# A change to a kernel

A Trainium2 kernel in raw Bass. Each change is traced through the code before it is run; then its result is given, and at the end why.

## The inputs

The reference program's inputs, by name, type and shape:

~~~text
x: float32 [8, 256, 512]
ctx_2048: float32 [8, 256, 512]
L0_attn_Wq: float32 [512, 2048]
L0_attn_Wk: float32 [512, 512]
L0_attn_Wv: float32 [512, 512]
L0_attn_Wo: float32 [2048, 512]
L0_attn_bo: float32 [512]
L0_xattn_ssm_kernel: float32 [32, 512]
L0_xattn_D: float32 [32]
L0_ffn_w_gate_up: float32 [4096, 512]
L0_ffn_w_proj: float32 [512, 2048]
~~~

## The kernel

This version passes the check below. Parts that the changes do not touch are left out, as marked.

~~~python
from contextlib import ExitStack
import concourse.bass as bass
import numpy as np
from concourse import mybir
F32 = mybir.dt.float32
F16 = mybir.dt.float16
BF16 = mybir.dt.bfloat16
I32 = mybir.dt.int32
ALU = mybir.AluOpType
ACT = mybir.ActivationFunctionType
AX_X = mybir.AxisListType.X
ABSMAX = bass.bass_isa.ReduceOp.absmax
P = 128
B, S, D = 8, 256, 512
TT = S // P
DB = D // P
NH, NG, DH = 32, 8, 64
REP = NH // NG
# ... lines 19 to 21 left out
CAUSAL = S + P
HM, HD = 32, 8
ND = HD // 2 + 1
WRAP = HD + ND - 1
LB = D // P
HID = 4 * D
HB = HID // P
GROUP = 64
WQT = (2 * HID * D + D * HID) // (P * 512) // B
GUT = 2 * HID // P // B
LN_EPS = 1e-5
# ... lines 33 to 39 left out
def decoder_layer(nc, x, ctx_pairs, wq, wk, wv, wo, bo, kern, dcoef, w_gu, w_p, rope_cos, rope_sin, dist, ident, head_rows, out):
    x2_d = nc.dram_tensor("x2_scratch", (B * S, D), F32).ap()
    kpad_d = nc.dram_tensor("kernel_padded", (HM, P + D), F32).ap()
    guq_d = nc.dram_tensor("gate_up_ternary", (2 * HID, D), BF16).ap()
    pq_d = nc.dram_tensor("proj_ternary", (D, HID), BF16).ap()
    x_t = x.rearrange("b (i p) d -> b p i d", p=P)
    x2_t = x2_d.rearrange("(b i p) d -> b p i d", i=TT, p=P)
# ... lines 47 to 51 left out
    with ExitStack() as stack:
        def sem(name):
            return stack.enter_context(nc.semaphore(name))
        def sb_in(where):
            return lambda name, shape, dt=F32: where.enter_context(nc.sbuf_tensor(name, shape, dt))
        sb = sb_in(stack)
        bank = stack.enter_context(nc.psum_tensor("bank", [P, 8, 512], F32))
        ident_s = sb("ident_s", [P, P])
        ln_stats = sb("ln_stats", [P, TT, 6])
# ... lines 61 to 80 stand in the diff
            sin_k = sb1("sin_k", [P, S])
            dist_s = sb1("dist_s", [P, CAUSAL])
            bo_s = sb1("bo_s", [P, D])
            head_rows_s = sb1("head_rows_s", [P, 2])
            rsum = sb1("rsum", [P, 2 * S])
            rinv = sb1("rinv", [P, 2 * S // SQ])
            ctx32 = sb1("ctx32", [P, 2, 2, S])
            wffn = sb1("wffn", [P, WQT, 512])
            w_bf = sb1("w_bf", [P, WQT, 512], BF16)
            gsum = sb1("gsum", [P, WQT, 512 // GROUP])
            gscale = sb1("gscale", [P, WQT, 512 // GROUP], BF16)
            gthr = sb1("gthr", [P, WQT, 512 // GROUP])
            ghalf = sb1("ghalf", [P, WQT, 512 // GROUP])
            wmax = sb1("wmax", [P, 4])
            wtop = sb1("wtop", [P, 4])
            wpow = sb1("wpow", [P, 4])
            winv = sb1("winv", [P, 4])
            wscale = sb1("wscale", [P, 4])
            undo_q = sb1("undo_q", [P, 1])
            undo_k = sb1("undo_k", [P, 1])
            undo_o = sb1("undo_o", [P, 1])
            dcol = sb1("dcol", [HM, 1])
# ... lines 103 to 118 stand in the diff
                stage = sb3("stage", [P, LB, S])
                h3_hi = sb3("h3_hi", [P, 2, DB, S], F16)
# ... lines 121 to 127 stand in the diff
                rms = sb3("rms", [P, S // SQ])
                rmsT = sb3("rmsT", [P, S])
                hn_hi = sb3("hn_hi", [P, HB, S], F16)
                hn_lo = sb3("hn_lo", [P, HB, S], F16)
                ones = sb3("ones", [P, P])
        wq_raw = region_a[:].rearrange("p (k n) -> p k n", k=DB)
        wo_raw = region_b[:].rearrange("p (k n) -> p k n", k=CB)
        wk_raw = region_c[:, 0:DB * KV].rearrange("p (k n) -> p k n", k=DB)
        wv_raw = region_c[:, DB * KV:2 * DB * KV].rearrange("p (k n) -> p k n", k=DB)
# ... lines 137 to 140 left out
        ctx_hi = region_b[:, 4096:6144].bitcast(F16).rearrange("p (c s) -> p c s", c=CB)
        ctx_lo = region_b[:, 6144:8192].bitcast(F16).rearrange("p (c s) -> p c s", c=CB)
        sc = region_c[:].rearrange("p (n h c) -> p n h c", n=3, h=REP)
        kpad = w_bf[0:HM].rearrange("p t n -> p (t n)").bitcast(F32)[:, 0:P + D]
        wffn_q = wffn[:].bitcast(BF16)
        W_ORDER = [(wk_raw, NH * DH, KV, w_hi, w_lo), (wv_raw, NH * DH + KV, KV, w_hi, w_lo),
                   (wq_raw, 0, NH * DH, w_hi, w_lo), (wo_raw, 0, D, wo_hi, wo_lo)]
# ... lines 148 to 163 left out
        ln_step = sem("ln_step")
        var_done = sem("var_done")
        rstd_done = sem("rstd_done")
        ln_done = sem("ln_done")
        t_filled = sem("t_filled")
# ... lines 169 to 171 left out
        v_filled = sem("v_filled")
# ... lines 173 to 193 left out
        x2_ready = sem("x2_ready")
        x2_stored = sem("x2_stored")
        w_rounded = sem("w_rounded")
        gsum_done = sem("gsum_done")
        gstep = sem("gstep")
        split_done = sem("split_done")
        sign_done = sem("sign_done")
# ... lines 201 to 207 stand in the diff
        h2_done = sem("h2_done")
        t2_filled = sem("t2_filled")
        qT_done = sem("qT_done")
        toep_in = [sem(f"toep_in{p}") for p in range(2)]
        kv_ready = sem("kv_ready")
        y_filled = sem("y_filled")
        y_free = sem("y_free")
# ... lines 215 to 219 left out
        h3_done = sem("h3_done")
# ... lines 221 to 235 left out
        hn_lo_done = sem("hn_lo_done")
        down_filled = sem("down_filled")
# ... lines 238 to 240 left out
        QUANT_STORES = 16 * (1 + WQT - GUT)
# ... lines 242 to 246 left out
        def wait_apart(eng, signal, value):
            eng.wait_ge(signal, value)
            eng.sem_inc(passed, 1)
        block = stack.enter_context(nc.Block())
        @block.sync
        def _(sp):
            def load_x(b):
                sp.dma_start(xin[:], x_t[b]).then_inc(xin_in, 16)
            def load_residual(b):
                sp.dma_start(xres[:], x_t[b]).then_inc(xres_in, 16)
            def load_ffn(b):
                sp.dma_start(wffn[:, 0:GUT, :], gu_t[b]).then_inc(wffn_in, 16)
                sp.dma_start(wffn[:, GUT:WQT, :].rearrange("p a (c d) -> p (a c) d", d=S), p_t[b]).then_inc(wffn_in, 16)
            def store_ffn(b):
                sp.wait_ge(quant_done, WQT * (b + 1))
                sp.dma_start(guq_t[b], wffn_q[:, 0:GUT, 0:512]).then_inc(quant_stored, 16)
                for t in range(WQT - GUT):
                    sp.dma_start(pq_t[b, :, 2 * t:2 * t + 2, :],
                                 wffn_q[:, GUT + t, 0:512].rearrange("p (c d) -> p c d", d=S)).then_inc(quant_stored, 16)
            def store_x2(b):
                sp.wait_ge(x2_ready, TT * (b + 1))
                sp.dma_start(x2_t[b], xres[:]).then_inc(x2_stored, 16)
            sp.dma_start(ident_s[:], ident).then_inc(consts_in, 16)
            load_x(0)
# ... lines 271 to 277 left out
            sp.dma_start(head_rows_s[:], head_rows).then_inc(consts_in, 16)
            sp.dma_start(wo_raw, wo.rearrange("(k p) n -> p k n", p=P)).then_inc(w_in[I_O], 16)
            sp.dma_start(kpad[:, P:P + D], kern).then_inc(kern_in, 16)
            sp.dma_start(dcol[:], dcoef.rearrange("(h a) -> h a", a=1)).then_inc(kern_in, 16)
            load_residual(0)
            sp.wait_ge(kpad_step, 2)
# ... lines 284 to 310 stand in the diff
            with sp.Fori(0, HM // 2 - 1) as hp:
                for p in range(2):
                    sp.wait_ge(y_filled, 2 * hp + p + 1)
                    load_head(2 * hp + p + 2, p)
            with sp.Fori(0, B) as b:
                sp.wait_ge(y_done, TT * (b + 1))
                sp.dma_start(out_t[b], x2r[:, bass.ds(TT * b, TT), :]).then_inc(out_stored, 16)
            sp.wait_ge(out_stored, 16 * B)
        @block.tensor
        def _(pe):
            def split_product(dst, pairs, first, last):
                n = len(pairs)
                for k, ((lh, ll), (rh, rl)) in enumerate(pairs):
                    pe.matmul(dst, lh, rh, start=first and k == 0, stop=False)
                    pe.matmul(dst, lh, rl, start=False, stop=False)
                    mm = pe.matmul(dst, ll, rh, start=False, stop=last and k == n - 1)
                return mm
            def turn(b, i):
                pe.wait_ge(ln_done, TT * b + i + 1)
                for k in range(DB):
                    mm = pe.transpose(bank[:, i, k * P:(k + 1) * P], xin[:, i, k * P:(k + 1) * P], ident_s[:])
                mm.then_inc(t_filled, 1)
            def feature_tile(dst, col):
                return split_product(dst, [((w_hi[:, k, col:col + P], w_lo[:, k, col:col + P]), (hT_hi[:, k, :], hT_lo[:, k, :]))
                                           for k in range(DB)], True, True)
            def project_keys(b):
                pe.wait_ge(hT_lo_done, TT * (b + 1))
                for u in range(2):
                    for t in range(2):
                        mm = feature_tile(bank[:, u, t * S:(t + 1) * S], NH * DH + (2 * u + t) * P)
                    mm.then_inc(k_filled, 1)
            def project_queries(b, units):
                for u in units:
# ... lines 344 to 347 left out
                    for t in range(2):
                        mm = feature_tile(bank[:, u % 2, t * S:(t + 1) * S], (2 * u + t) * P)
                    mm.then_inc(q_filled, 1)
            def project_values(b):
                for i in range(TT):
                    pe.wait_ge(q_parts, NG * (b + 1) - 1 + i)
                    mm = split_product(bank[:, i, :],
                                       [((hT_hi[:, k, i * P:(i + 1) * P], hT_lo[:, k, i * P:(i + 1) * P]),
                                         (w_hi[:, k, NH * DH + KV:], w_lo[:, k, NH * DH + KV:])) for k in range(DB)],
                                       True, True)
                    mm.then_inc(v_filled, 1)
            def scores(b, g):
# ... lines 360 to 365 left out
                for h in range(REP):
                    q = qT1[:, REP * (g // 2) + h, :]
                    pe.matmul(bank[:, 2 + h, 0:S], kz[:, g // 2, g % 2, 0:P], q, start=True, stop=True)
                    mm = pe.matmul(bank[:, 2 + h, S:CAUSAL], kz[:, g // 2, g % 2, P:S], q[:, P:S], start=True, stop=True)
                    mm.then_inc(sc_filled, 1)
            def values(b, g):
# ... lines 372 to 375 left out
                for o in range(2):
                    dst = bank[:, 6 + o, :].rearrange("p (h s) -> p h s", h=2)
                    pe.matmul(dst, v1[:, 0, g, :], sc[:, n, o:REP:2, 0:S], start=True, stop=False)
                    mm = pe.matmul(dst[:, :, P:S], v1[:, 1, g, :], sc[:, n, o:REP:2, S:CAUSAL], start=False, stop=True)
                    mm.then_inc(pv_filled, 1)
            def output(b, i):
                if i == 0:
                    pe.wait_ge(ctx_lo_done, NG * (b + 1))
                    pe.wait_ge(pv_free, (NG + 1) * b + NG + 1)
                cols = slice(i * P, (i + 1) * P)
                mm = split_product(bank[:, 6 + i, :],
                                   [((ctx_hi[:, c, cols], ctx_lo[:, c, cols]), (wo_hi[:, c, :], wo_lo[:, c, :]))
                                    for c in range(CB)], True, True)
                mm.then_inc(wo_filled, 1)
            def attend(b, first=False, last=False):
                for step in range(STEPS):
                    if step < NG:
                        scores(b, step)
                    if step < TT and not first:
                        output(b - 1, step)
# ... lines 396 to 413 left out
            project_queries(0, range(NG))
            project_values(0)
            pe.wait_ge(w_lo_done, 4)
            attend(0, first=True)
            with pe.Fori(1, B - 1) as b:
                attend(b)
# ... lines 420 to 443 stand in the diff
                    for k in range(LB):
                        mm = pe.transpose(bank[:, 6 + i, k * P:(k + 1) * P], stage[:, k, i * P:(i + 1) * P], ident_s[:])
                    mm.then_inc(to_filled, 1)
            def turn_h3(b):
                for i in range(TT):
                    pe.wait_ge(h3_done, TT * b + i + 1)
                    for k in range(DB):
                        mm = pe.transpose(bank[:, 6 + i, k * P:(k + 1) * P], hbuf[:, i, k * P:(k + 1) * P], ident_s[:])
                    mm.then_inc(t3_filled, 1)
            def up(b, p, n, guarded):
                if n == 0:
                    pe.wait_ge(h3_lo_done, TT * (b + 1))
                if guarded:
                    pe.wait_ge(hid_done, HB // 2 * b + n - 1)
                for half in range(2):
                    for t in range(2):
                        dst = bank[:, 2 * half + n % 2, t * S:(t + 1) * S]
                        col = half * HID + (2 * n + t) * P
                        for k in range(DB):
                            pe.matmul(dst, guT[:, k, col:col + P], h3_hi[:, p, k, :], start=(k == 0), stop=False)
                            mm = pe.matmul(dst, guT[:, k, col:col + P], h3_lo[:, p, k, :], start=False, stop=(k == DB - 1))
                mm.then_inc(up_filled, 1)
            def sum_squares(b, p, guarded):
                pe.wait_ge(sqsum_done, HB // 2 * (b + 1))
                if guarded:
                    pe.wait_ge(y_done, TT * b)
                for t in range(2):
# ... lines 471 to 483 stand in the diff
                    if n == 1 and not first:
                        sum_squares(b - 1, 1 - p, True)
                    if n == 3 and not last:
                        turn_out(b + 1)
                    if n == 5 and not last:
# ... lines 489 to 497 left out
            with pe.Fori(1, B // 2 - 1) as i:
# ... lines 499 to 505 left out
        def _(act):
            def high(b, i):
                act.wait_ge(t_filled, TT * b + i + 1)
                act.activation(hT_hi[:, :, i * P:(i + 1) * P], bank[:, i, :].rearrange("p (k s) -> p k s", k=DB),
                               ACT.Copy, scale=ACT_SCALE).then_inc(hT_hi_done, 1)
            def project(b):
                for i in range(TT):
                    act.wait_ge(v_filled, TT * b + i + 1)
                    act.activation(v1[:, i, :, 0:DH], bank[:, i, :].rearrange("p (g c) -> p g c", g=NG),
# ... lines 515 to 542 left out
            for n, (raw, col, width, hi, lo) in enumerate(W_ORDER):
                act.wait_ge(wscale_step, 4 * (n + 1))
                act.activation(hi[:, :, col:col + width], raw, ACT.Copy, scale=wscale[:, n:n + 1]).then_inc(w_hi_done, 1)
            for i in range(TT):
                high(0, i)
            act.wait_ge(fills, 2)
            project(0)
# ... lines 550 to 561 stand in the diff
            def stage_out(b):
                act.copy(stage[:].rearrange("p l (h r) -> p l h r", r=HD),
                         outT[:, :, bass.ds(b, 1), :, :].rearrange("p l a h r -> p l (a h) r")).then_inc(staged, 1)
            def high3(b, p):
                for i in range(TT):
                    act.wait_ge(t3_filled, TT * b + i + 1)
                    act.activation(h3_hi[:, p, :, i * P:(i + 1) * P], bank[:, 6 + i, :].rearrange("p (k s) -> p k s", k=DB),
                                   ACT.Copy, scale=ACT_SCALE).then_inc(h3_hi_done, 1)
            def square_of(b, p, n, first):
                act.wait_ge(hid_done, HB // 2 * b + n + 1)
                if n >= 2 or not first:
                    act.wait_ge(sqsum_done, HB // 2 * b + n - 1)
                act.activation(square[:, n % 2], hid[:, p, 2 * n:2 * n + 2, :].rearrange("p a s -> p (a s)"),
# ... lines 575 to 578 left out
            def ffn(b, p, first=False, last=False):
# ... lines 580 to 582 left out
                for n in range(HB // 2):
                    act.wait_ge(up_filled, HB // 2 * b + n + 1)
                    act.activation(silu[:, n % 2], bank[:, n % 2, :], ACT.Silu, scale=1.0 / ACT_SCALE).then_inc(silu_done, 1)
# ... lines 586 to 591 left out
                square_of(b, p, HB // 2 - 1, first)
            act.wait_ge(mix_done, HM + 1)
# ... lines 594 to 597 left out
            with act.Fori(1, B // 2 - 1) as i:
# ... lines 599 to 605 left out
        def _(dve):
            def statistics(src, i, n):
                dve.bn_stats(ln_stats[:, i, :], src).then_inc(ln_step, 1)
                wait_apart(dve, ln_step, 2 * n + 1)
                dve.bn_aggr(ln_mv[:, i, :], ln_stats[:, i, :]).then_inc(ln_step, 1)
            def standardise(dst, src, i, n, done):
                dve.wait_ge(rstd_done, n + 1)
                dve.tensor_scalar(dst, src, ln_mv[:, i, 0:1], ln_rstd[:, i:i + 1], ALU.subtract, ALU.mult).then_inc(done, 1)
            def prepare(b):
                dve.wait_ge(xin_in, 16 * (b + 1))
                for i in range(TT):
                    statistics(xin[:, i, :], i, TT * b + i)
            def prepared(b):
                for i in range(TT):
                    standardise(xin[:, i, :], xin[:, i, :], i, b, ln_done)
            def low(b, i):
                dve.wait_ge(hT_hi_done, TT * b + i + 1)
                dve.scalar_tensor_tensor(hT_lo[:, :, i * P:(i + 1) * P], bank[:, i, :].rearrange("p (k s) -> p k s", k=DB),
                                         ACT_SCALE, hT_hi[:, :, i * P:(i + 1) * P], ALU.mult, ALU.subtract
                                         ).then_inc(hT_lo_done, 1)
            def rotate(n, u, cos, sin, parts_done):
                src = bank[:, u, :].rearrange("p (t s) -> p t s", t=2)
                def table(t, rows):
                    return t[rows].unsqueeze(1).to_broadcast([rows.stop - rows.start, 2, S])
                dve.tensor_tensor(parts[:, n, 0], src, table(cos, slice(0, P)), ALU.mult)
                lower, upper = slice(0, DH), slice(DH, P)
                dve.tensor_tensor(parts[lower, n, 1], src[upper], table(sin, upper), ALU.mult)
                dve.tensor_tensor(parts[upper, n, 1], src[lower], table(sin, lower), ALU.mult).then_inc(parts_done, 1)
            def rotate_keys(b, first=False):
# ... lines 635 to 639 left out
                for u in range(2):
                    dve.wait_ge(k_parts, 2 * b + u + 1)
                    dve.tensor_tensor(parts[:, u, 0], parts[:, u, 0], parts[:, u, 1], ALU.add).then_inc(k_summed, 1)
                for u in range(2):
                    dve.wait_ge(k_summed, 2 * b + u + 1)
                    for v in range(2):
                        last = dve.tensor_scalar(kz[:, 2 * u:2 * u + 2, v, :], parts[:, u, 0], head_rows_s[:, v:v + 1], None, ALU.mult)
# ... lines 647 to 655 left out
            def bias(b, g):
                for h in range(REP):
                    dve.wait_ge(sc_filled, REP * (NG * b + g) + h + 1)
                    last = dve.scalar_tensor_tensor(sc[:, g % 3, h, :], dist_s[:], SLOPES[REP * g + h],
                                                    bank[:, 2 + h, 0:CAUSAL], ALU.mult, ALU.add)
                last.then_inc(biased, 1)
            def normalise(b, g):
                for o in range(2):
                    dve.wait_ge(pv_filled, 2 * (NG * b + g) + o + 1)
                    dve.transpose(rsum[o * DH:(o + 1) * DH], bank[DH:P, 6 + o, :]).then_inc(rsum_turned, 1)
# ... lines 666 to 668 left out
                dve.transpose(rsum[:], rinv[:].unsqueeze(2).to_broadcast([P, 2 * S // SQ, SQ])).then_inc(rsum_done, 1)
                dve.wait_ge(rsum_done, NG * b + g + 1)
                if g >= 2:
                    dve.wait_ge(ctx_lo_done, NG * b + g - 1)
                for o in range(2):
                    rows = slice(o * DH, (o + 1) * DH)
# ... lines 675 to 688 stand in the diff
                for step in range(STEPS):
                    if step < NG:
                        bias(b, step)
                    if step < TT and not first:
                        output(b - 1, step)
                    if step == PREP_AT and not last:
# ... lines 695 to 701 left out
                    if step >= 2:
                        if step == 2 and not first:
                            dve.wait_ge(x2_ready, TT * b)
                        normalise(b, step - 2)
                    if step == GROUPS_AT:
                        dve.wait_ge(w_rounded, b + 1)
                        dve.tensor_reduce(gsum[:], w_bf[:].rearrange("p t (n c) -> p t n c", c=GROUP), AX_X, ALU.add,
# ... lines 709 to 714 left out
            for n, (raw, col, width, hi, lo) in enumerate(W_ORDER):
# ... lines 716 to 723 left out
                one = slice(n, n + 1)
# ... lines 725 to 731 left out
                dve.tensor_scalar(wscale[:, one], winv[:, one], W_TOP, None, ALU.mult).then_inc(wscale_step, 1)
                dve.wait_ge(w_hi_done, n + 1)
                dve.scalar_tensor_tensor(lo[:, :, col:col + width], raw, wscale[:, one], hi[:, :, col:col + width],
                                         ALU.mult, ALU.subtract).then_inc(w_lo_done, 1)
            for dst, n, by in ((undo_q, I_Q, 1.0 / (ACT_SCALE * W_TOP)), (undo_k, I_K, 1.0 / (ACT_SCALE * W_TOP))):
                dve.tensor_scalar(dst[:], wpow[:, n:n + 1], by, None, ALU.mult).then_inc(tables_done, 1)
            dve.tensor_scalar(undo_o[:], wpow[:, I_V:I_V + 1], wpow[:, I_O:I_O + 1], 1.0 / (ACT_SCALE * W_TOP * W_TOP * V_DOWN),
                              ALU.mult, ALU.mult).then_inc(tables_done, 1)
            dve.wait_ge(consts_in, 16 * N_CONST)
            dve.wait_ge(tables_done, 3)
            dve.tensor_scalar(cos_k[:], cos_q[:], undo_k[:], None, ALU.mult).then_inc(tables_done, 1)
            dve.tensor_scalar(sin_k[:], sin_q[:], undo_k[:], None, ALU.mult).then_inc(tables_done, 1)
            dve.wait_ge(tables_done, 5)
            dve.tensor_scalar(cos_q[:], cos_q[:], undo_q[:], None, ALU.mult).then_inc(tables_done, 1)
            dve.tensor_scalar(sin_q[:], sin_q[:], undo_q[:], None, ALU.mult).then_inc(tables_done, 1)
# ... lines 747 to 749 left out
            dve.tensor_tensor(kpad[:, P:P + 1], kpad[:, P:P + 1], dcol[:], ALU.add).then_inc(kpad_step, 1)
            for i in range(TT):
                low(0, i)
            dve.wait_ge(tables_done, 7)
            rotate_keys(0, first=True)
            rotate_queries(0, range(NG))
            dve.sem_inc(pv_free, 1)
            attend(0, first=True)
# ... lines 758 to 777 stand in the diff
                    h = 2 * hp + p
                    dve.wait_ge(y_filled, h + 1)
                    y = bank[:, 4 * p:4 * p + 4, :].rearrange("p l (b n r) -> p (l b) n r", b=B, r=HD)
                    q = qT[:, :, :, bass.ds(h, 1), :].rearrange("p l b a r -> p (l b) (a r)")
                    q_ahead = bass.AP(q.tensor, q.offset, [q.ap[0], [HM * WRAP, LB * B], [1, ND], [1, HD]])
                    dve.wait_ge(mix_done, h + 1)
                    dve.tensor_tensor(prod[:, :, :, 0:ND].rearrange("p c r n -> p c n r"), y[:, :, 0:ND, :], q_ahead, ALU.mult)
                    for n in range(1, ND - 1):
                        for lo_r, hi_r, to in ((0, HD - n, n), (HD - n, HD, 0)):
# ... lines 787 to 793 stand in the diff
                for i in range(TT):
                    tok = x2r[:, bass.ds(TT * b + i, 1), :].rearrange("p a d -> p (a d)")
                    dve.wait_ge(to_filled, TT * b + i + 1)
                    dve.tensor_tensor(tok, bank[:, 6 + i, :], tok, ALU.add).then_inc(x3_done, 1)
                    wait_apart(dve, x3_done, TT * b + i + 1)
                    statistics(tok, i, 2 * B * TT + TT * b + i)
# ... lines 800 to 806 stand in the diff
                    dve.scalar_tensor_tensor(h3_lo[:, p, :, i * P:(i + 1) * P], bank[:, 6 + i, :].rearrange("p (k s) -> p k s", k=DB),
                                             ACT_SCALE, h3_hi[:, p, :, i * P:(i + 1) * P], ALU.mult, ALU.subtract
                                             ).then_inc(h3_lo_done, 1)
            def gated(b, p, n):
                dve.wait_ge(silu_done, HB // 2 * b + n + 1)
                dve.scalar_tensor_tensor(hid[:, p, 2 * n:2 * n + 2, :].rearrange("p a s -> p (a s)"), bank[:, 2 + n % 2, :],
                                         1.0 / ACT_SCALE, silu[:, n % 2], ALU.mult, ALU.mult).then_inc(hid_done, 1)
            def mean_square(b):
                dve.wait_ge(sum_filled, b + 1)
                dve.transpose(sumT[:], bank[:, 4, 0:S]).then_inc(sum_turned, 1)
                wait_apart(dve, sum_turned, b + 1)
                dve.tensor_scalar(mean[:], sumT[:].rearrange("p (n c) -> p n c", c=SQ)[:, :, 0], 1.0 / (HID * ACT_SCALE ** 2),
                                  RMS_EPS / ACT_SCALE ** 2, ALU.mult, ALU.add).then_inc(mean_done, 1)
            def spread_rms(b):
                wait_apart(dve, rms_done, b + 1)
                dve.transpose(rmsT[:], rms[:].unsqueeze(2).to_broadcast([P, S // SQ, SQ])).then_inc(rms_turned, 1)
            def scaled(b, p, q):
                if q == 0:
                    dve.wait_ge(rms_turned, b + 1)
                    dve.wait_ge(square_done, HB // 2 * (b + 1))
                h = hid[:, p, 4 * q:4 * q + 4, :]
                dve.tensor_tensor(h, h, rmsT[:].unsqueeze(1).to_broadcast([P, 4, S]), ALU.mult).then_inc(hn_done, 1)
            def low_hidden(b, p, q):
                dve.wait_ge(hn_hi_done, 4 * b + q + 1)
                rows = slice(4 * q, 4 * q + 4)
                dve.tensor_tensor(hn_lo[:, rows, :], hid[:, p, rows, :], hn_hi[:, rows, :], ALU.subtract).then_inc(hn_lo_done, 1)
            def finish(b):
                for i in range(TT):
                    tok = x2r[:, bass.ds(TT * b + i, 1), :].rearrange("p a d -> p (a d)")
                    dve.wait_ge(down_filled, TT * b + i + 1)
                    dve.scalar_tensor_tensor(tok, bank[:, 4 + i, :], 1.0 / ACT_SCALE, tok, ALU.mult, ALU.add).then_inc(y_done, 1)
            def ffn(b, p, first=False, last=False):
                for n in range(HB // 2):
# ... lines 840 to 856 left out
            dve.wait_ge(mix_done, HM + 1)
# ... lines 858 to 863 left out
            with dve.Fori(1, B // 2 - 1) as i:
# ... lines 865 to 868 left out
            mean_square(B - 1)
            spread_rms(B - 1)
            for q in range(4):
                scaled(B - 1, 1, q)
                low_hidden(B - 1, 1, q)
            finish(B - 1)
# ... lines 875 to 885 stand in the diff
                    pool.tensor_tensor(qT1[:, 2 * u:2 * u + 2, :], parts[:, u % 2, 0], parts[:, u % 2, 1], ALU.add).then_inc(q_ready, 1)
            def mask(b, g):
                wait_apart(pool, exp_done, NG * b + g + 1)
                s = sc[:, g % 3]
                for col in (0, S):
                    last = pool.affine_select(s[:, :, col:col + P], s[:, :, col:col + P], pattern=[[0, REP], [1, P]],
                                              compare_op=ALU.is_ge, fill=0.0, base=0, channel_multiplier=-1)
                last.then_inc(masked, 1)
            def low_ctx(b, g):
                pool.wait_ge(ctx_hi_done, NG * b + g + 1)
                pool.tensor_tensor(ctx_lo[:, 2 * g:2 * g + 2, :], ctx32[:, g % 2], ctx_hi[:, 2 * g:2 * g + 2, :],
                                   ALU.subtract).then_inc(ctx_lo_done, 1)
            def group_scales(b):
                wait_apart(pool, gsum_done, b + 1)
                pool.tensor_scalar(gscale[:], gsum[:], 1.0 / GROUP, 1e-8, ALU.mult, ALU.max).then_inc(gstep, 1)
                wait_apart(pool, gstep, 2 * b + 1)
                pool.tensor_scalar(ghalf[:], gscale[:], 0.5, None, ALU.mult)
                pool.tensor_scalar(gthr[:], gscale[:], 257.0 / 512.0, None, ALU.mult).then_inc(gstep, 1)
# ... lines 904 to 906 left out
            def spread(a, t):
                return a[:, t, :].unsqueeze(2).to_broadcast([P, NS, GROUP])
            def thresholds(b, t):
                w = groups(w_bf[:, t, :])
                pool.tensor_tensor(groups(wffn_q[:, t, 0:512]), w, spread(gthr, t), ALU.add)
                pool.tensor_tensor(groups(wffn_q[:, t, 512:1024]), w, spread(gthr, t), ALU.subtract).then_inc(split_done, 1)
            def ternary(b, t, parts=range(4)):
                base = 3 * (WQT * b + t)
                w, below, above = w_bf[:, t, :], wffn_q[:, t, 0:512], wffn_q[:, t, 512:1024]
                for part in parts:
                    if part == 0:
                        pool.wait_ge(sign_done, WQT * b + t + 1)
                        pool.tensor_tensor(above, above, below, ALU.add).then_inc(quant_step, 1)
                        continue
                    pool.wait_ge(quant_step, base + part)
                    if part == 1:
                        pool.tensor_tensor(groups(above), groups(above), spread(ghalf, t), ALU.mult).then_inc(quant_step, 1)
                    if part == 2:
                        pool.tensor_tensor(below, above, w, ALU.subtract).then_inc(quant_step, 1)
                    if part == 3:
                        pool.tensor_tensor(below, w, below, ALU.add).then_inc(quant_done, 1)
# ... lines 928 to 930 left out
            def attend(b, first=False, last=False):
                for step in range(STEPS):
# ... lines 933 to 936 left out
                    if step == PREP_AT and not last:
                        deviation(b + 1)
# ... lines 939 to 953 left out
            pool.memset(exponent[:], -0.5).then_inc(fills, 1)
            for n in range(4):
                if n == 1:
                    pool.wait_ge(fills, 1)
                    deviation(0)
# ... lines 959 to 961 left out
            pool.memset(v1[:, :, :, DH:P], 1.0).then_inc(fills, 1)
            add_parts(0, range(NG))
            attend(0, first=True)
            with pool.Fori(1, B - 1) as b:
                attend(b)
# ... lines 967 to 975 stand in the diff
                    c = cpair[:, p]
                    ahead = bass.AP(c.tensor, c.offset, [c.ap[0], [WRAP, LB * B], [1, ND], [1, HD]])
                    here = c[:, :, 0:HD].unsqueeze(2).to_broadcast([P, LB * B, ND, HD])
                    pool.tensor_tensor(kv[:, p].rearrange("p c (n r) -> p c n r", r=HD), here, ahead, ALU.mult).then_inc(kv_ready, 1)
            def accumulate(b, p, n):
                wait_apart(pool, square_done, HB // 2 * b + n + 1)
                if n == 0:
                    pool.tensor_copy(sqsum[:, p], square[:, 0]).then_inc(sqsum_done, 1)
                else:
                    pool.wait_ge(sqsum_done, HB // 2 * b + n)
                    pool.tensor_tensor(sqsum[:, p], sqsum[:, p], square[:, n % 2], ALU.add).then_inc(sqsum_done, 1)
            def inverse_rms(b):
                pool.wait_ge(mean_done, b + 1)
                pool.tensor_tensor(rms[:], mean[:], exponent[:].to_broadcast([P, S // SQ]), ALU.pow).then_inc(rms_done, 1)
            def ffn(b, p, first=False, last=False):
                for n in range(HB // 2):
                    accumulate(b, p, n)
# ... lines 993 to 1000 stand in the diff
                ffn(2 * i, 0)
                ffn(2 * i + 1, 1)
            ffn(B - 2, 0)
            ffn(B - 1, 1, last=True)
            inverse_rms(B - 1)
# ... lines 1006 to 1015 left out
    return cos, sin, dist, np.eye(P, dtype=np.float32), rows
def kernel(x, ctx_2048, L0_attn_Wq, L0_attn_Wk, L0_attn_Wv, L0_attn_Wo, L0_attn_bo, L0_xattn_ssm_kernel, L0_xattn_D,
# ... lines 1018 to 1020 left out
    def by_tiles(w, heads):
        w = np.asarray(w)
        return w.reshape(D, KT, 2, heads, DH // 2, 2).transpose(0, 1, 3, 5, 2, 4).reshape(D, -1)
    c = np.asarray(ctx_2048).reshape(B, HM, HD, LB, P).transpose(1, 4, 3, 0, 2)[:, ::-1]
    c = np.concatenate([c, c[..., 0:WRAP - HD]], axis=-1).reshape(HM, P, LB * B, WRAP)
# ... lines 1026 to 1034 left out
    out = nc.dram_tensor("out", (B, S, D), F32, kind="ExternalOutput").ap()
# ... lines 1036 to 1038 left out
~~~

## The check

Each version is built for the chip and then run in the instruction-level simulator with its race detector on. The run must end, and the outputs must be finite and agree with the reference within bounds. A version can fail by a data race, a semaphore race, a deadlock, NaN or inf, wrong values, a read of memory that it has not written, or a refusal by the build. The simulator fills memory that was never written with NaN and refuses most reads of bytes that still belong to an earlier tile.

## Change 1, to the kernel above

~~~diff
--- before.py
+++ after.py
@@ -61,20 +61,24 @@
         ln_mv = sb("ln_mv", [P, TT, 2])
         ln_var = sb("ln_var", [P, TT])
         ln_rstd = sb("ln_rstd", [P, TT])
+        ln2_stats = sb("ln2_stats", [P, B * TT, 6])
+        ln2_mv = sb("ln2_mv", [P, B * TT, 2])
+        ln2_var = sb("ln2_var", [P, B * TT])
+        ln2_rstd = sb("ln2_rstd", [P, B * TT])
         exponent = sb("exponent", [P, 1])
         with ExitStack() as p1:
             sb1 = sb_in(p1)
             w_hi = sb1("w_hi", [P, DB, NH * DH + 2 * KV], F16)
             w_lo = sb1("w_lo", [P, DB, NH * DH + 2 * KV], F16)
+            hT_hi = sb1("hT_hi", [P, DB, S], F16)
+            hT_lo = sb1("hT_lo", [P, DB, S], F16)
+            xin = sb1("xin", [P, TT, D])
             wo_hi = sb1("wo_hi", [P, CB, D], F16)
             wo_lo = sb1("wo_lo", [P, CB, D], F16)
             region_a = sb1("region_a", [P, 8192])
             region_b = sb1("region_b", [P, 8192])
             region_c = sb1("region_c", [P, 3 * REP * CAUSAL])
-            xin = sb1("xin", [P, TT, D])
             xres = sb1("xres", [P, TT, D])
-            hT_hi = sb1("hT_hi", [P, DB, S], F16)
-            hT_lo = sb1("hT_lo", [P, DB, S], F16)
             cos_q = sb1("cos_q", [P, S])
             sin_q = sb1("sin_q", [P, S])
             cos_k = sb1("cos_k", [P, S])
@@ -103,16 +107,16 @@
         with ExitStack() as p2:
             sb2 = sb_in(p2)
             x2r = sb2("x2r", [P, B * TT, D])
+            hbuf = sb2("hbuf", [P, TT, D])
+            toep = sb2("toep", [P, 2, D])
+            cpair = sb2("cpair", [P, 2, LB * B, WRAP])
+            kv = sb2("kv", [P, 2, LB * B, ND * HD])
             outT = sb2("outT", [P, LB, B, HM, HD])
             guT = sb2("guT", [P, DB, 2 * HID], BF16)
             pT = sb2("pT", [P, HB, D], BF16)
-            hbuf = sb2("hbuf", [P, TT, D])
             with ExitStack() as p2a:
                 sb2a = sb_in(p2a)
                 qT = sb2a("qT", [P, LB, B, HM, WRAP])
-                toep = sb2a("toep", [P, 2, D])
-                cpair = sb2a("cpair", [P, 2, LB * B, WRAP])
-                kv = sb2a("kv", [P, 2, LB * B, ND * HD])
                 prod = sb2a("prod", [P, LB * B, HD, HD])
             with ExitStack() as p3:
                 sb3 = sb_in(p3)
@@ -121,7 +125,7 @@
                 h3_lo = sb3("h3_lo", [P, 2, DB, S], F16)
                 silu = sb3("silu", [P, 2, 2 * S])
                 hid = sb3("hid", [P, 2, HB, S])
-                square = sb3("square", [P, 2, 2 * S])
+                square = toep
                 sqsum = sb3("sqsum", [P, 2, 2 * S])
                 sumT = sb3("sumT", [P, S])
                 mean = sb3("mean", [P, S // SQ])
@@ -201,7 +205,6 @@
         quant_step = sem("quant_step")
         quant_done = sem("quant_done")
         quant_stored = sem("quant_stored")
-        phase1_over = sem("phase1_over")
         x2r_in = sem("x2r_in")
         tern_in = sem("tern_in")
         qT_free = sem("qT_free")
@@ -284,27 +287,32 @@
             sp.dma_start(kpad_d, kpad).then_inc(kpad_stored, 16)
             sp.wait_ge(kpad_stored, 16)
             load_ffn(0)
-            with sp.Fori(0, B - 1) as b:
-                sp.wait_ge(t_filled, TT * (b + 1))
-                load_x(b + 1)
-                store_ffn(b)
-                sp.wait_ge(quant_stored, QUANT_STORES * (b + 1))
-                load_ffn(b + 1)
-                store_x2(b)
-                sp.wait_ge(x2_stored, 16 * (b + 1))
-                load_residual(b + 1)
-            store_ffn(B - 1)
-            store_x2(B - 1)
-            sp.wait_ge(quant_stored, QUANT_STORES * B)
-            sp.wait_ge(x2_stored, 16 * B)
-            sp.sem_inc(phase1_over, 1)
-            sp.dma_start(x2r[:], x2_d.rearrange("(n p) d -> p n d", p=P)).then_inc(x2r_in, 16)
             def load_head(h, p):
                 src = bass.AP(kpad_d.tensor, h * (P + D) + 1, [[1, P], [1, D]])
                 sp.dma_start(toep[:, p, :], src).then_inc(toep_in[p], 16)
                 sp.dma_start(cpair[:, p], ctx_pairs[h]).then_inc(toep_in[p], 16)
+            def turn_over(b):
+                store_x2(b - 1)
+                sp.wait_ge(x2_stored, 16 * b)
+                load_residual(b)
+                store_ffn(b - 1)
+                sp.wait_ge(quant_stored, QUANT_STORES * b)
+                load_ffn(b)
+            sp.wait_ge(t_filled, TT)
+            load_x(1)
+            with sp.Fori(1, B - 1) as b:
+                sp.wait_ge(t_filled, TT * (b + 1))
+                load_x(b + 1)
+                turn_over(b)
+            turn_over(B - 1)
+            sp.wait_ge(v_filled, TT * B)
+            n = (B - 1) * TT
+            sp.dma_start(x2r[:, 0:n, :], x2_d[0:n * P].rearrange("(n p) d -> p n d", p=P)).then_inc(x2r_in, 16)
             for h in range(2):
                 load_head(h, h)
+            store_ffn(B - 1)
+            sp.wait_ge(quant_stored, QUANT_STORES * B)
+            sp.wait_ge(h2_done, 1)
             sp.dma_start_transpose(guT[:], guq_d).then_inc(tern_in, 16)
             sp.wait_ge(tern_in, 16)
             sp.dma_start_transpose(pT[:], pq_d).then_inc(tern_in, 16)
@@ -420,24 +428,28 @@
             attend(B - 1, last=True)
             for i in range(TT):
                 output(B - 1, i)
+            def convolve(h, p):
+                pe.wait_ge(kv_ready, h + 1)
+                for l in range(LB):
+                    dst = bank[:, 4 * p + l, :].rearrange("p (b c) -> p b c", c=HD * HD)[:, :, 0:ND * HD]
+                    for m in range(l + 1):
+                        d = l - m
+                        mm = pe.matmul(dst, toep[:, p, d * P:(d + 1) * P], kv[:, p, m * B:(m + 1) * B, :],
+                                       start=(m == 0), stop=(m == l))
+                mm.then_inc(y_filled, 1)
+            convolve(0, 0)
             with pe.Fori(0, B) as b:
                 for i in range(TT):
                     pe.wait_ge(h2_done, TT * b + i + 1)
                     for k in range(LB):
-                        mm = pe.transpose(bank[:, i, k * P:(k + 1) * P], hbuf[:, i, k * P:(k + 1) * P], ident_s[:])
+                        mm = pe.transpose(bank[:, 6 + i, k * P:(k + 1) * P], hbuf[:, i, k * P:(k + 1) * P], ident_s[:])
                     mm.then_inc(t2_filled, 1)
-            with pe.Fori(0, HM // 2) as hp:
+            pe.wait_ge(qT_free, TT * B)
+            convolve(1, 1)
+            with pe.Fori(1, HM // 2) as hp:
                 for p in range(2):
-                    h = 2 * hp + p
-                    pe.wait_ge(kv_ready, h + 1)
-                    pe.wait_ge(y_free, h + 1)
-                    for l in range(LB):
-                        dst = bank[:, 4 * p + l, :].rearrange("p (b c) -> p b c", c=HD * HD)[:, :, 0:ND * HD]
-                        for m in range(l + 1):
-                            d = l - m
-                            mm = pe.matmul(dst, toep[:, p, d * P:(d + 1) * P], kv[:, p, m * B:(m + 1) * B, :],
-                                           start=(m == 0), stop=(m == l))
-                    mm.then_inc(y_filled, 1)
+                    pe.wait_ge(y_free, 2 * hp + p - 1)
+                    convolve(2 * hp + p, p)
             def turn_out(b):
                 pe.wait_ge(staged, b + 1)
                 for i in range(TT):
@@ -471,13 +483,15 @@
                     mm = pe.matmul(bank[:, 4, 0:S], ones[:], sqsum[:, p, t * S:(t + 1) * S], start=(t == 0), stop=(t == 1))
                 mm.then_inc(sum_filled, 1)
             def down(b):
-                pe.wait_ge(hn_lo_done, 4 * (b + 1))
-                for i in range(TT):
-                    for c in range(HB):
+                for c in range(HB):
+                    if c % 4 == 0:
+                        pe.wait_ge(hn_lo_done, 4 * b + c // 4 + 1)
+                    for i in range(TT):
                         pe.matmul(bank[:, 4 + i, :], hn_hi[:, c, i * P:(i + 1) * P], pT[:, c, :], start=(c == 0), stop=False)
                         mm = pe.matmul(bank[:, 4 + i, :], hn_lo[:, c, i * P:(i + 1) * P], pT[:, c, :], start=False,
                                        stop=(c == HB - 1))
-                    mm.then_inc(down_filled, 1)
+                        if c == HB - 1:
+                            mm.then_inc(down_filled, 1)
             def ffn(b, p, first=False, last=False):
                 for n in range(HB // 2):
                     up(b, p, n, not first or n >= 2)
@@ -550,12 +564,10 @@
             with act.Fori(0, B - 1) as b:
                 attend(b)
             attend(B - 1, last=True)
-            act.wait_ge(phase1_over, 1)
-            act.sem_inc(qT_free, TT)
             with act.Fori(0, B) as b:
                 for i in range(TT):
                     act.wait_ge(t2_filled, TT * b + i + 1)
-                    src = bank[:, i, :].rearrange("p (l h r) -> p l h r", l=LB, r=HD)
+                    src = bank[:, 6 + i, :].rearrange("p (l h r) -> p l h r", l=LB, r=HD)
                     dst = qT[:, :, bass.ds(b, 1), i * (HM // TT):(i + 1) * (HM // TT), :].rearrange("p l a h r -> p l (a h) r")
                     act.copy(dst[:, :, :, 0:HD], src)
                     act.copy(dst[:, :, :, HD:WRAP], src[:, :, :, 0:WRAP - HD]).then_inc(qT_free, 1)
@@ -675,14 +687,14 @@
                     last = dve.tensor_tensor(ctx32[rows, g % 2], bank[0:DH, 6 + o, :].rearrange("p (h s) -> p h s", h=2),
                                              rsum[rows].rearrange("p (h s) -> p h s", h=2), ALU.mult)
                 last.then_inc(pv_free, 1)
-            def output(b, i):
+            def output(b, i, dst=None):
                 if i == 0:
                     dve.wait_ge(xres_in, 16 * (b + 1))
                 dve.wait_ge(wo_filled, TT * b + i + 1)
                 scratch = ctx32[:].rearrange("p a h s -> p (a h s)")[:, i * D:(i + 1) * D]
                 dve.scalar_tensor_tensor(scratch, bank[:, 6 + i, :], undo_o[:], bo_s[:], ALU.mult, ALU.add).then_inc(wo_undone, 1)
                 dve.wait_ge(wo_undone, TT * b + i + 1)
-                dve.tensor_tensor(xres[:, i, :], xres[:, i, :], scratch, ALU.add).then_inc(x2_ready, 1)
+                dve.tensor_tensor(xres[:, i, :] if dst is None else dst, xres[:, i, :], scratch, ALU.add).then_inc(x2_ready, 1)
                 if i == TT - 1:
                     dve.sem_inc(pv_free, 1)
             def attend(b, first=False, last=False):
@@ -758,20 +770,30 @@
             with dve.Fori(1, B - 1) as b:
                 attend(b)
             attend(B - 1, last=True)
+            def statistics2(n):
+                step = 2 * B * TT + 2 * n
+                dve.bn_stats(ln2_stats[:, n, :], x2r[:, n, :]).then_inc(ln_step, 1)
+                dve.wait_ge(ln_step, step + 1)
+                dve.bn_aggr(ln2_mv[:, n, :], ln2_stats[:, n, :]).then_inc(ln_step, 1)
+            dve.wait_ge(x2r_in, 16)
+            for n in range((B - 1) * TT):
+                statistics2(n)
             for i in range(TT):
-                output(B - 1, i)
-            dve.wait_ge(phase1_over, 1)
-            dve.wait_ge(x2r_in, 16)
-            with dve.Fori(0, B) as b:
-                for i in range(TT):
-                    wait_apart(dve, qT_free, TT * b + i + 1)
-                    tok = x2r[:, bass.ds(TT * b + i, 1), :].rearrange("p a d -> p (a d)")
-                    statistics(tok, i, B * TT + TT * b + i)
-                for i in range(TT):
-                    tok = x2r[:, bass.ds(TT * b + i, 1), :].rearrange("p a d -> p (a d)")
-                    standardise(hbuf[:, i, :], tok, i, B + b, h2_done)
-            dve.wait_ge(qT_free, TT * (B + 1))
-            dve.sem_inc(y_free, 2)
+                output(B - 1, i, x2r[:, (B - 1) * TT + i, :])
+            for i in range(TT):
+                dve.wait_ge(x2_ready, TT * (B - 1) + i + 1)
+                statistics2((B - 1) * TT + i)
+            for n in range(B * TT):
+                if n == 0:
+                    dve.wait_ge(rstd_done, B + 1)
+                if n == (B - 1) * TT:
+                    dve.wait_ge(rstd_done, B + 2)
+                if n >= 2:
+                    dve.wait_ge(qT_free, n - 1)
+                dve.tensor_scalar(hbuf[:, n % 2, :], x2r[:, n, :], ln2_mv[:, n, 0:1], ln2_rstd[:, n:n + 1],
+                                  ALU.subtract, ALU.mult).then_inc(h2_done, 1)
+            dve.wait_ge(qT_free, TT * B)
+            dve.wait_ge(quant_stored, QUANT_STORES * B)
             dve.sem_inc(mix_done, 1)
             with dve.Fori(0, HM // 2) as hp:
                 for p in range(2):
@@ -787,7 +809,7 @@
                             last = dve.tensor_tensor(prod[:, :, to:to + hi_r - lo_r, ND - 1 + n], y[:, :, n, lo_r:hi_r],
                                                      q[:, :, lo_r:hi_r], ALU.mult)
                     last.then_inc(y_free, 1)
-                    dve.wait_ge(y_free, h + 3)
+                    dve.wait_ge(y_free, h + 1)
                     dve.tensor_reduce(outT[:, :, :, bass.ds(h, 1), :].rearrange("p l b a r -> p (l b) (a r)"), prod[:], AX_X,
                                       ALU.add).then_inc(mix_done, 1)
             def residual(b):
@@ -800,7 +822,7 @@
             def residual_standardised(b):
                 for i in range(TT):
                     tok = x2r[:, bass.ds(TT * b + i, 1), :].rearrange("p a d -> p (a d)")
-                    standardise(hbuf[:, i, :], tok, i, 2 * B + b, h3_done)
+                    standardise(hbuf[:, i, :], tok, i, B + 2 + b, h3_done)
             def low3(b, p):
                 for i in range(TT):
                     dve.wait_ge(h3_hi_done, TT * b + i + 1)
@@ -875,11 +897,14 @@
         @block.gpsimd
         def _(pool):
             NS = 512 // GROUP
-            def deviation(n):
-                wait_apart(pool, ln_step, 2 * TT * (n + 1))
-                pool.tensor_scalar(ln_var[:], ln_mv[:, :, 1], LN_EPS, None, ALU.add).then_inc(var_done, 1)
+            def deviation(n, steps=None, mv=ln_mv, var=ln_var, rstd=ln_rstd, tiles=slice(0, TT)):
+                wait_apart(pool, ln_step, 2 * TT * (n + 1) if steps is None else steps)
+                v, r = var[:, tiles], rstd[:, tiles]
+                pool.tensor_scalar(v, mv[:, tiles, 1], LN_EPS, None, ALU.add).then_inc(var_done, 1)
                 pool.wait_ge(var_done, n + 1)
-                pool.tensor_tensor(ln_rstd[:], ln_var[:], exponent[:].to_broadcast([P, TT]), ALU.pow).then_inc(rstd_done, 1)
+                pool.tensor_tensor(r, v, exponent[:].to_broadcast([P, tiles.stop - tiles.start]), ALU.pow).then_inc(rstd_done, 1)
+            def deviation3(b):
+                deviation(B + 2 + b, 2 * TT * (2 * B + b + 1))
             def add_parts(b, units):
                 for u in units:
                     pool.wait_ge(q_parts, NG * b + u + 1)
@@ -967,9 +992,8 @@
             attend(B - 1, last=True)
             for step in range(2):
                 late_ternary(B - 1, step)
-            pool.wait_ge(phase1_over, 1)
-            with pool.Fori(0, B) as b:
-                deviation(B + b)
+            for n, tiles in enumerate((slice(0, (B - 1) * TT), slice((B - 1) * TT, B * TT))):
+                deviation(B + n, 2 * (B * TT + tiles.stop), ln2_mv, ln2_var, ln2_rstd, tiles)
             with pool.Fori(0, HM // 2) as hp:
                 for p in range(2):
                     pool.wait_ge(toep_in[p], 32 * (hp + 1))
@@ -993,8 +1017,8 @@
                     if n == 0 and not first:
                         inverse_rms(b - 1)
                     if n == 2 and not last:
-                        deviation(2 * B + b + 1)
-            deviation(2 * B)
+                        deviation3(b + 1)
+            deviation3(0)
             ffn(0, 0, first=True)
             ffn(1, 1)
             with pool.Fori(1, B // 2 - 1) as i:
~~~

### Trace

**1. The hunks in order.**
- Four `ln2_*` tensors, one slot per token tile; `hT_hi`, `hT_lo`, `xin` move up behind `w_lo`.
- Phase 2: `hbuf`, `toep`, `cpair`, `kv` move behind `x2r`. `square` becomes `toep`. Semaphore `phase1_over` goes.
- SP: `turn_over` reorders stores and loads; `x2r`, `toep`, `cpair` load before phase 1 has ended; the last batch skips DRAM.
- PE: `convolve(0, 0)` before the h2 transposes, which move to banks 6 and 7; `y_free` counts change; `down` runs chunk-outer.
- ACT: reads banks 6 and 7, no initial `qT_free`.
- DVE: `output` takes a `dst`; `statistics2`; unrolled standardising; `y_free` wait `h + 1`.
- Pool: `deviation` takes tensors and tiles; `deviation3`.

**2. Space.** Per-partition bytes in phase 1: `w_hi` and `w_lo` 24576 each (0..49152), hT pair to 53248, `xin` to 57344, wo pair to 90112, `region_a` to 122880, `region_b` to 155648, `region_c` to 174080, `xres` to 178176, four tables to 182272, `dist_s` to 183808, `bo_s` to 185856, then `head_rows_s` 8, `rsum` 2048, `rinv` 64 (32-wide squares assumed), `ctx32` to 192072, `wffn` to 204360, `w_bf` to 210504, small ones to 211272. Outer tensors add 596 and the new 640, giving 212508. The Trainium skill's SBUF page gives about 208 KiB usable, 212992. It fits by a few hundred bytes before rounding small tensors to 32 bytes.

**3. Phase 2 addresses.** `x2r` 0..32768, `hbuf` to 36864, `toep` to 40960, `cpair` to 44032, `kv` to 54272, `outT` to 87040, `guT` to 119808, `pT` to 136192, `qT` to 185344, `prod` to 193536. So `x2r`, `hbuf`, `toep`, `cpair` lie wholly in `w_hi`/`w_lo`.

**4. Are the early loads over live weights?** SP does `sp.wait_ge(v_filled, TT * B)`, 16. The last increment is on `project_values(7)`, whose waits `q_parts >= 63 + i` put all query units before it. PE matmuls complete in program order, as the tensor engine page states, so every read of `w_hi`/`w_lo` is over. `kv` covers `hT_hi`, `hT_lo` and 1 KiB of `xin`; Pool writes it after `toep_in[p]`, signalled by DMAs issued after the same wait. `v_filled` carries this one.

**5. The remaining overlays.** `outT` covers wo tiles: DVE passed `wo_filled` 16 in `output(7, 1)`. `guT` and `pT` cover `wo_lo`, `region_a` and part of `region_b`: SP waits `h2_done` 1, which DVE raises after that output, and PE's output followed all scores and values. `qT` covers `region_b`, `region_c`, `xres`, tables and `bo_s`: ACT waits `t2_filled`, behind `h2_done`, behind `x2_ready` 16. With starts rounded to 32 bytes, `prod` reaches 1440 bytes into `wffn`: is the last ternary store still reading it? DVE has `dve.wait_ge(quant_stored, QUANT_STORES * B)` before the mixing loop.

**6. SP order.** b = 1: `t_filled` 4, `load_x(2)`, then `x2_ready` 2, `x2_stored` 16, `load_residual(1)`, `quant_done` WQT, stores, `load_ffn(1)`. b = 6: `load_x(7)`, stores batch 5. `turn_over(7)` stores batch 6 and loads residual 7. Thus `x2_d[0:14 * P]` is complete (`x2_stored` 112) when read. Could `x2_ready` ahead of `load_ffn` make a cycle? `output(b - 1, 1)` is at step 1 of `attend(b)`, and DVE's `w_rounded` wait is at the later `GROUPS_AT` only if that constant exceeds 1; the ACT rounding position is left out. No printed line closes a cycle.

**7. End of phase 1.** DVE waits `x2r_in` 16 after `attend(7)`; SP's requirements for it are `x2_ready` 14, `quant_done` of batch 6 and `v_filled`, none needing later DVE work. Tiles 14 and 15 are written by `output(7, i, x2r[...])`, disjoint from the DMA's 0:14, and read after `x2_ready` 15 and 16.

**8. Counts.** `ln_step` is 32 after phase 1. `statistics2(n)` waits 33 + 2n: exactly all earlier increments and its own `bn_stats`. Pool waits 60 and 64. `var_done` and `rstd_done` then stand at 10, so DVE's waits 9 and 10 are right. `deviation3(b)` waits 64 + 4(b + 1), uses n = 10 + b; `residual_standardised` waits `rstd_done` 11 + b. The first deviation reads slots 0:14 while DVE writes 14 and 15: separate bytes.

**9. Standardising ring.** Tiles 0 and 1 need no free wait. Tile n waits `qT_free` n - 1, meaning tile n - 2 has been copied by ACT, so both `hbuf[n % 2]` and bank 6 + n % 2 are free when PE sees `h2_done` n + 1. Tile 15 waits 14; the final count is 16. Removing ACT's initial increment matches.

**10. Convolution banks.** `convolve(0, 0)` takes banks 0..3, which could still be read by ACT `project` or DVE `bias`. PE's own values for batch 7 consumed v1 and the biased, masked scores, so those reads ended. `convolve(1, 1)` takes 4..7 after `qT_free` 16. Head 2 waits `y_free` 1, head 31 waits 30: the products of heads 0 and 29 are done. DVE's reduce waits `h + 1`, its own product. The earlier starting 2 is consistently gone.

**11. Deadlock around the first head.** PE needs `kv_ready` 1, Pool needs `rstd_done` work, which needs `output(7)`: PE issues it before `convolve(0, 0)`. `load_head(0)` and `(1)` stand before `store_ffn(7)` on SP. Head 2's loads follow the transposes, which need only `quant_stored` and `h2_done` 1. No loop.

**12. `square = toep`.** Same shape, [P, 2, 512]. ACT waits `mix_done` HM + 1 before phase 3; that follows the last `y_filled`, so PE is done with `toep`. `ones` now falls on old `w_bf` bytes; its memset is left out.

**13. `down`.** Groups for i = 0, 1 interleave in banks 4 and 5; the PSUM page limits the clearing by a first matmul to its own bank, so neither disturbs the other. Chunk c waits `4b + c // 4 + 1`, matching `low_hidden`'s quarters. The earlier write of bank 4 follows `mean_square`'s read, since DVE runs that before `low_hidden`; `finish(b - 1)` is covered by `y_done` in `sum_squares`. Both `down_filled` marks come at c = 15, in order.

**14. `wait_apart` dropped in `statistics2`.** Its wait is plain with constants; Pool's `ternary` also waits and increments one semaphore, `quant_step`, plainly, so that form is accepted.

**15. Weighing.** No fault was found. The riskiest access is the `x2r`/`toep` load over weight bytes while attention still runs, closed by `sp.wait_ge(v_filled, TT * B)`. Residual risk sits in left-out lines and the small SBUF margin. The forecast is a pass.

Verdict before the run: it passes the check (chance of passing: 77 in 100).

### Result

The version passed the check.

## Why change 1 passed

A near version failed with a data race:

~~~text
RaceCondition: Single-core race (core 0)
WRITE(prod) without proper synchronization with prior op READ(wffn) that updates quant_stored to 352, but this WRITE only waited on quant_stored >= 336. The prior op is SDMA packets on HWDGE queue of SP (qSPDynamicHW) engines 0,1,2,3,4,5,6,7,8,9,10,11,12,13,14,15 (#78 on engine 0).
Prior Instruction I-157 :  SP DMACopy wait:S[quant_done]>=48 out=[dt.bfloat16@gate_up_ternary_set+1835008:[[512, 128], [65536, 4], [1, 512]]] in=[dt.bfloat16@wffn_set:[[6144, 128], [1024, 4], [1, 512]]] queue=qSPDynamicHW mode=Copy oob_is_err=True cce_op=AluOpType.bypass single_packet=False ant_dge_precooked=True  update:S[quant_stored]+=16
[cut]
~~~

From that version to this one:

~~~diff
--- before.py
+++ after.py
@@ -794,4 +794,5 @@
                                   ALU.subtract, ALU.mult).then_inc(h2_done, 1)
             dve.wait_ge(qT_free, TT * B)
+            dve.wait_ge(quant_stored, QUANT_STORES * B)
             dve.sem_inc(mix_done, 1)
             with dve.Fori(0, HM // 2) as hp:
~~~

The near version broke at `prod`, which overlays the tail of phase 1. Recounted per partition, from the common base that follows the outer tensors and with starts rounded to 32 bytes, `prod` spans 185344..193536 and `wffn` starts at 192096, so 1440 bytes overlap, inside tile 0 of `wffn`. The `store_ffn(B - 1)` source for `gu_t`-sized data, `wffn_q[:, 0:GUT, 0:512]`, reads tile 0.

In the kernel before the change, SP raised `phase1_over` only after `sp.wait_ge(quant_stored, QUANT_STORES * B)`, and DVE waited on it. The change deletes that semaphore and moves the last store behind the `x2r`, `toep` and `cpair` loads. SP still waits before the `guT` transpose, but that reaches DVE only through the later loads of head 2, after its first writes of `prod`.

With WQT = 6 and GUT = 4, QUANT_STORES is 48. The near version's message names the pair: WRITE(prod) knew only `quant_stored` 336 = 48 × 7, likely through `x2r_in`, whose DMA follows `turn_over(B - 1)`; the READ(wffn) brings it to 352, the first of batch 7's three stores. The added `dve.wait_ge(quant_stored, QUANT_STORES * B)` asks for 384, all stores, before the mixing loop. The deciding rule comes from the message and agrees with the Trainium skill's DMA page: only the full completion count says that a DMA is over.

On a chip. No chip run of this version is shown, and a pass in the simulator leaves that open.

The trace in hindsight. The forecast was right. Step 5 decided it: it found the overlap of 1440 bytes and quoted the very line that the near version lacks. The `ln_step`, `rstd_done`, `qT_free` and `y_free` counts all agree with the code. Step 4 is incomplete: `kv` at 44032..54272 also covers the end of `w_lo`, closed by the same `v_filled` wait. Step 15 ranked the weight overlay as riskiest, while the near version failed at `prod`. Steps 6 and 12 named left-out lines; step 10 leans on the left-out waits of `values`, and step 13 on the left-out DVE `ffn` order. The pass settles the fit for the build and these doubts for the simulator.

To carry over. When a change removes a phase-wide semaphore from a kernel with overlaid SBUF regions, list for each later writer which old readers, outstanding DMA stores included, that semaphore ordered, and find a full-count wait on the writer's own engine or its chain for each.
